# A change to a kernel

A Trainium2 kernel in raw Bass. Each change is traced through the code before it is run; then its result is given, and at the end why.

## The inputs

From the reference program:

~~~python
kernel_name = 'mk_adaln_attn_ffn_d1_seqx_r4_091a1c'
~~~

The reference program's inputs, by name, type and shape:

~~~text
x: float32 [32, 64, 1024]
itok_B_8_3872: int32 [32]
itok_B_0_15: int32 [32]
L0_cond_log_dt: float32 [64]
L0_cond_C: float32 [64, 64, 2]
L0_cond_log_A_real: float32 [64, 64]
L0_cond_A_imag: float32 [64, 64]
L0_cond_D: float32 [64]
L0_attn_Wq: float32 [1024, 1024]
L0_attn_Wk: float32 [256, 1024]
L0_attn_Wv: float32 [256, 1024]
L0_attn_Wo: float32 [1024, 1024]
L0_cond2_weights: float32 [16, 64, 64]
L0_ffn_W_base: float32 [1024, 1024]
L0_ffn_gate_W: float32 [8, 1024]
L0_ffn_A: float32 [8, 8, 1024]
L0_ffn_B: float32 [8, 1024, 8]
~~~

## The kernel

This version passes the check below. Parts that the changes do not touch are left out, as marked.

~~~python
from contextlib import ExitStack
import concourse.bass as bass
import numpy as np
from concourse import mybir
F32 = mybir.dt.float32
F32R = mybir.dt.float32r
I32 = mybir.dt.int32
U32 = mybir.dt.uint32
ALU = mybir.AluOpType
ACT = mybir.ActivationFunctionType
AX_X = mybir.AxisListType.X
P = 128
NB, S, L = 32, 64, 1024
TOK = NB * S
NJ = L // P
NMODE = 64
HD, NKV, REP = 32, 8, 4
NG = NKV // 4
NQT = NG * REP
NPAIR = NB // 2
# ... lines 21 to 23 left out
JOINT = [(0, 256), (256, 676), (676, NBASE)]
NCOND = 16
SCALING = 2.0
HB = 32
# ... lines 28 to 40 left out
CONSTS = {}
def _layout(*fields):
    at = 0
    for name, n in fields:
        CONSTS[name] = (at, n)
        at += n
    return at
NCONST = _layout(("ident", P), ("cos", S), ("sin", S), ("causal", S), ("pos", NJ), ("step", HB),
                 ("off", 3), ("off_rad", 3), ("half_pi", 1), ("chan", 1), ("iota8", NE))
def constants():
    t = np.zeros((P, NCONST), np.float32)
    def put(name, v):
        at, n = CONSTS[name]
        t[:, at:at + n] = v
    p = np.arange(P)
    put("ident", np.eye(P))
    inv_freq = (1.0 / np.float32(10000.0) ** (np.arange(0, HD, 2, dtype=np.float32) / HD)).astype(np.float32)
    freqs = np.outer(np.arange(S, dtype=np.float32), inv_freq).astype(np.float32)
    emb = np.concatenate([freqs, freqs], axis=-1)
    put("cos", np.cos(emb.astype(np.float64)).T[p % HD])
    sign = np.where(p % HD < HD // 2, -1.0, 1.0)[:, None]
    put("sin", sign * np.sin(emb.astype(np.float64)).T[p % HD])
# ... lines 63 to 75 left out
    return ap.unsqueeze(1).to_broadcast([ap.shape[0], n, ap.shape[1]])
def along(ap, n):
    return ap.unsqueeze(2).to_broadcast([ap.shape[0], ap.shape[1], n])
def build(nc, x_conv, x_nat, lens, cond, modes, d_skip,
          w_qk, w_v, w_o, w_cond, w_ffn, w_b, consts, out):
    ctx = ExitStack()
    with ctx:
        def sb(name, shape, dt=F32, stack=ctx):
            return stack.enter_context(nc.sbuf_tensor(name, shape, dt))
        def signal(name):
            return ctx.enter_context(nc.semaphore(name))
        def signals(name, ring):
            return [signal(f"{name}{i}") for i in range(ring)]
# ... lines 89 to 95 stand in the diff
        def C(name):
            at, n = CONSTS[name]
            return cst[:, at:at + n]
        s12 = ExitStack()
        y = [sb(f"y_{n}", [P, NJ, NB, S], F32R, s12) for n in ("hi", "lo")]
        WR = 3
        wraw = sb("wraw", [P, WR, NJ * P], F32, s12)
        wsp = [sb(f"w12_{n}", [P, WR, NJ * P], F32R, s12) for n in ("hi", "lo")]
        s1 = ExitStack()
        TR = 3
        toep = sb("toep", [P, TR, L], F32, s1)
        XH, XR = 2, 4
        xc = sb("xc", [P, XR, XH, NJ * NB], F32, s1)
# ... lines 109 to 126 left out
        rc = sb("rc", [P, RR, 512], F32, s2)
        rf = sb("rf", [P, RR, 512], F32, s2)
        SR = 3
        stg = [sb(f"stg_{n}", [P, SR, 512], F32R, s2) for n in ("hi", "lo")]
        s2.close()
        s12.close()
        s3 = ExitStack()
        wo = [sb(f"wo_{n}", [P, NQT, L], F32R, s3) for n in ("hi", "lo")]
        WS3 = 4
        wstage3 = sb("wstage3", [P, WS3, L], F32, s3)
        ot = [sb(f"ot_{n}", [P, 2, NQT, 2, S], F32R, s3) for n in ("hi", "lo")]
        xr = sb("xr", [P, 3, L], F32, s3)
        def k_slot(n):
# ... lines 140 to 161 stand in the diff
        xf_late = sb("xf_1", [P, 2, NJ, P], F32R, s4)
        WB_EARLY = 6
        wb_late = [sb(f"wb_{t}", [P, 2, NBASE], F32R, s4) for t in range(WB_EARLY, NJ)]
        NH = NE * RANK
        bexp_hi = sb("bexp_hi", [2 * NH, L], F32R, s4)
        bexp_lo = sb("bexp_lo", [2 * NH, L], F32R, s4)
        bexp_raw = sb("bexp_raw", [2 * NH, L], F32, s4)
        gt = sb("gt", [P, 8, NE], F32, s4)
        gi = sb("gi", [P, NE], U32, s4)
        gs = sb("gs", [P, 8], F32, s4)
        hw = sb("hw", [P, 2, NH], F32, s4)
        ht = sb("ht", [2 * NH, P], F32R, s4)
        late = 2 * L + 2 * NJ * P + 2 * (NJ - WB_EARLY) * NBASE + 3 * L + 10 * NE + 2 * NH + P
        sb("rest_of_wo", [P, 2 * NQT * L - late], F32, s4)
        WS4 = 3
        wstage4 = sb("wstage4", [P, WS4, NBASE], F32, s4)
        sb("ot_and_xr", [P, (WS3 * L + 4 * NQT * 2 * S + 3 * L) - WS4 * NBASE], F32, s4)
        x1 = [sb(f"x1_{n}", [P, L], F32, s4) for n in (0, 1)] + x1_late
        xf = [sb("xf_0", [P, 2, NJ, P], F32R, s4), xf_late]
        wb = [sb(f"wb_{t}", [P, 2, NBASE], F32R, s4) for t in range(WB_EARLY)] + wb_late
        s4.close()
        ld_cst, ld_prm, ld_len, ld_d = signal("ld_cst"), signal("ld_prm"), signal("ld_len"), signal("ld_d")
        ld_cond, ld_cmix = signal("ld_cond"), signal("ld_cmix")
        st_zero, st_k = signal("st_zero"), signals("st_k", 2)
        ld_toep, ld_xc = signals("ld_toep", TR), signals("ld_xc", XR)
# ... lines 187 to 193 stand in the diff
        a_set, v_set, v_rho, v_ang, v_cs = [signal(n) for n in (
            "a_set", "v_set", "v_rho", "v_ang", "v_cs")]
        g_zero, v_cidx, v_len, v_valid = [signal(n) for n in (
            "g_zero", "v_cidx", "v_len", "v_valid")]
        g_mag, a_mag, v_ph, v_round, a_sin, v_tab = [signal(n) for n in (
            "g_mag", "a_mag", "v_ph", "v_round", "a_sin", "v_tab")]
        pe_k, v_ke, v_k = [signal(n) for n in (
            "pe_k", "v_ke", "v_k")]
        pe_conv, v_mask, a_yhi, g_ylo = [signal(n) for n in (
# ... lines 203 to 225 stand in the diff
        PASSES = ((0, 0), (0, 1), (1, 0))
        names64 = ("dt", "ar", "rho", "rho32", "th", "k", "r", "vr", "v32", "e1", "tanh", "sh", "ch",
                   "cm1", "nr", "ni", "den", "t0", "t1", "t2", "gr", "gi", "cr", "ci")
        def M(name):
            return t64[:, names64.index(name), :]
        LOGDT, LOGA, AIM, CRE, CIM = (prm[:, i, :] for i in range(5))
        def load_parameters(sp):
            for half in (slice(0, NMODE), slice(NMODE, P)):
                sp.dma_start(prm[half, :, :], modes).then_inc(ld_prm, 16)
            sp.dma_start(cst[:], consts).then_inc(ld_cst, 16)
            sp.dma_start(d_row[:], d_skip.rearrange("(a h) -> a h", a=1)).then_inc(ld_d, 16)
            sp.dma_start(len_i[:], lens.partition_broadcast(P)).then_inc(ld_len, 16)
# ... lines 238 to 262 left out
        def exponents(gp, g):
            if 2 * g > 0:
                gp.wait_ge(v_tab, 2 * g)
            hs = slice(g * HGRP, (g + 1) * HGRP)
# ... lines 267 to 280 left out
        def phase_rates(v):
# ... lines 282 to 287 left out
            chain(v, v.tensor_scalar(M("k"), M("k"), ROUND, None, ALU.subtract))
# ... lines 289 to 293 left out
            chain(v, v.tensor_scalar(M("t1"), M("t0"), ROUND, None, ALU.subtract))
            v.scalar_tensor_tensor(M("v32"), M("vr"), float(HB), M("t1"), ALU.mult, ALU.subtract).then_inc(v_ang, 1)
            v.wait_ge(v_ang, 1)
        def phases(v, g):
            hs = slice(g * HGRP, (g + 1) * HGRP)
# ... lines 299 to 302 left out
            for i, part in enumerate((0, 0, 1)):
                v.tensor_scalar(rn[:, i, :], ph[:, part, :], C("off")[:, i:i + 1], ROUND, ALU.add, ALU.add).then_inc(v_ph, 1)
            v.wait_ge(v_ph, 5 * g + 5)
            for i, part in enumerate((0, 0, 1)):
                v.scalar_tensor_tensor(rn[:, i, :], rn[:, i, :], ROUND, ph[:, part, :],
                                                    ALU.subtract, ALU.subtract).then_inc(v_round, 1)
        def first_tables(v):
# ... lines 310 to 327 left out
            chain(v, v.tensor_tensor(M("gi"), M("t2"), M("k"), ALU.subtract))
# ... lines 329 to 334 left out
            v.tensor_tensor(M("cr"), M("t0"), M("t1"), ALU.subtract)
            chain(v, v.tensor_tensor(M("ci"), M("t2"), M("k"), ALU.add))
        def tables(v, g):
            hs = slice(g * HGRP, (g + 1) * HGRP)
# ... lines 339 to 342 left out
            chain(v, v.tensor_tensor(rn[:, 0, :], rn[:, 0, :], rn[:, 1, :], ALU.subtract))
# ... lines 344 to 348 left out
        def kernels_pe(pe, g):
# ... lines 350 to 352 left out
            for h in range(HGRP):
                cols = slice(h * HB, (h + 1) * HB)
                mm = pe.matmul(ps[0:HB, 4 + g % 2, cols], ltab[:, cols], rtab[:, cols], start=True, stop=True)
            mm.then_inc(pe_k, 1)
        def kernels_out(v, g):
# ... lines 358 to 360 left out
            v.tensor_copy(ksb[:, g % 2, :], ps[0:HB, 4 + g % 2, 0:GC]).then_inc(v_ke, 1)
# ... lines 362 to 372 left out
        def conv_loads(sp):
# ... lines 374 to 379 left out
            for h in range(S):
# ... lines 381 to 388 left out
                sp.dma_start(toep[:, h % TR, :], bass.AP(kpad, h * (KROW + 1), [[1, P], [1, L]])).then_inc(ld_toep[h % TR], 16)
# ... lines 390 to 392 left out
        def convolve(pe, h):
# ... lines 394 to 400 left out
            for d in range(NJ):
                mm = pe.matmul(ps[:, n % 4, i * 256 + d * NB:(i + 1) * 256], toep[:, h % TR, d * P:(d + 1) * P],
                               xc[:, (h // XH) % XR, h % XH, 0:(NJ - d) * NB], start=(d == 0), stop=(d == NJ - 1))
            mm.then_inc(pe_conv, 1)
# ... lines 405 to 410 left out
        def conv_masks(v):
# ... lines 412 to 420 left out
            for n in range(S // 2):
# ... lines 422 to 431 left out
                v.tensor_tensor(ym[:, n % 2, :, :], bank(n % 4).rearrange("p (i c) -> p i c", i=2),
# ... lines 433 to 435 left out
        def y_pair(part, n, i):
            return y[part][:, :, :, 2 * n + i]
        def ym_pair(n, i):
            return ym[:, n % 2, i, :].rearrange("p (j b) -> p j b", b=NB)
        def conv_hi(act):
# ... lines 441 to 444 left out
            for n in range(S // 2):
# ... lines 446 to 450 left out
                act.activation(y_pair(0, n, 0), ym_pair(n, 0), ACT.Copy)
                act.activation(y_pair(0, n, 1), ym_pair(n, 1), ACT.Copy).then_inc(a_yhi, 1)
        def conv_lo(gp):
# ... lines 454 to 456 left out
            for n in range(S // 2):
# ... lines 458 to 461 left out
                gp.tensor_tensor(y_pair(1, n, 0), ym_pair(n, 0), y_pair(0, n, 0).bitcast(F32), ALU.subtract)
                gp.tensor_tensor(y_pair(1, n, 1), ym_pair(n, 1), y_pair(0, n, 1).bitcast(F32), ALU.subtract).then_inc(g_ylo, 1)
        NU = NG + NQT
        def w_slot(m):
            return slice(0, 2) if m < 0 else slice((m + 2) % WR, (m + 2) % WR + 1)
# ... lines 467 to 478 left out
        def weight_hi(act, m):
            w_loaded(act, m)
            if w_users(m) > 0:
                act.wait_ge(pe_unit, w_users(m))
            act.activation(wsp[0][:, w_slot(m), :], wraw[:, w_slot(m), :], ACT.Copy).then_inc(a_whi, 1)
        def weight_lo(gp, m):
            gp.wait_ge(a_whi, m + 2)
            gp.tensor_tensor(wsp[1][:, w_slot(m), :], wraw[:, w_slot(m), :],
                                        wsp[0][:, w_slot(m), :].bitcast(F32), ALU.subtract).then_inc(g_wlo, 1)
        NVB = TOK // P // 2
        A, Z = NU - 2, NU - 1
        ORDER = [(m, g) for m in range(A) for g in range(4)] + \
                [(A, 0), (Z, 0), (A, 1), (A, 2), (A, 3), (Z, 1), (Z, 2), (Z, 3)]
        N_Z0, N_A3 = ORDER.index((Z, 0)), ORDER.index((A, 3))
        def next_weights(n):
            return Z if n == 4 * A - 2 else n // 4 + 1 if n % 4 == 0 and n // 4 + 1 < Z else None
        def qkv_transfers(sp):
# ... lines 496 to 506 stand in the diff
                    load_weights(sp, i // 4 + WR)
                if (m, g) == (NG + 1, 0):
                    for last in range(NVB + 4 * NG, NVB + 4 * NG + SR):
                        sp.wait_ge(st_stg[last % SR], 16 * 2 * (last // SR + 1))
                    load_kv(sp, 0)
                    load_kv(sp, 1)
                if (m, g) == (Z, 3):
                    sp.wait_ge(pe_unit, NU + 1)
                    load_q(sp, 1)
                    for t in range(WS3):
                        load_w3(sp, t)
                sp.wait_ge(a_rhi, i + 1)
                sp.wait_ge(v_rlo, i + 1)
                for part in range(2):
                    src = stg[part][:, n % SR, :]
                    if m < NG:
                        sp.dma_start(k_dram[part][m, :, g * 512:(g + 1) * 512], src.bitcast(F32)).then_inc(st_stg[n % SR], 16)
                    else:
                        sp.dma_start(q_dram[part][8 * g:8 * g + 8, :, m - NG, :].rearrange("b p s -> p b s"), src.rearrange("p (b s) -> p b s", s=S).bitcast(F32)).then_inc(st_stg[n % SR], 16)
                if (m, g) == (Z, 0):
                    for last in range(n - SR + 1, n + 1):
                        sp.wait_ge(st_stg[last % SR], 16 * 2 * (last // SR + 1))
                    sp.wait_ge(a_whi, NU + 1)
                    sp.wait_ge(g_wlo, NU + 1)
                    sp.wait_ge(pe_unit, NU - 1)
# ... lines 532 to 535 left out
            for t in range(WS3, NQT):
# ... lines 537 to 540 left out
            for n in range(NVB + 4 * NU - SR, NVB + 4 * NU):
                sp.wait_ge(st_stg[n % SR], 16 * 2 * (n // SR + 1))
        def qkv_matmuls(pe):
# ... lines 544 to 551 left out
            for n in range(NVB):
                for t in range(2):
                    tok = slice((2 * n + t) * P, (2 * n + t + 1) * P)
                    for j in range(NJ):
                        for a, b in PASSES:
                            mm = pe.matmul(ps[:, n, t * 256:(t + 1) * 256], yt[a][:, j, tok], wv[b][:, j, :],
                                           start=(j == 0 and a + b == 0), stop=(j == NJ - 1 and a == 1))
                mm.then_inc(pe_v, 1) if n < NVB - 1 else mm.then_inc(pe_unit, 1)
            for m, g in ORDER:
                if g == 0:
                    pe.wait_ge(a_whi, m + 2)
                    pe.wait_ge(g_wlo, m + 2)
                if (m, g) == (Z, 1):
# ... lines 565 to 571 stand in the diff
                for j in range(NJ):
                    for a, b in PASSES:
                        mm = pe.matmul(ps[:, 4 * (m % 2) + g, :], w[a][:, j, :], yt[b][:, j, g * 512:(g + 1) * 512],
                                       start=(j == 0 and a + b == 0), stop=(j == NJ - 1 and a == 1))
                mm.then_inc(pe_m, 1) if g < 3 else mm.then_inc(pe_unit, 1)
        def v_ready(eng, n):
            if n < NVB - 1:
                eng.wait_ge(pe_v, n + 1)
            else:
                eng.wait_ge(pe_unit, 1)
        def m_ready(eng, n):
            m, g = ORDER[n]
            if g < 3:
                if sum(other < 3 for _, other in ORDER[:n + 1]) > 0:
                    eng.wait_ge(pe_m, sum(other < 3 for _, other in ORDER[:n + 1]))
            else:
                eng.wait_ge(pe_unit, m + 2)
        def staging_free(eng, n):
            if n >= SR:
                eng.wait_ge(st_stg[(n - SR) % SR], 16 * 2 * ((n - SR) // SR + 1))
        def qkv_hi(act):
            act.wait_ge(g_ylo, S // 2)
# ... lines 594 to 600 stand in the diff
                act.wait_ge(g_rsum, n + 1)
                staging_free(act, NVB + n)
                act.activation(stg[0][:, (NVB + n) % SR, :], rf[:, n % RR, :], ACT.Copy).then_inc(a_rhi, 1)
                if n == N_Z0 + 1:
# ... lines 605 to 617 stand in the diff
                v.wait_ge(a_rhi, n + 1)
                v.tensor_tensor(stg[1][:, s, :], rf[:, n % RR, :], stg[0][:, s, :].bitcast(F32), ALU.subtract).then_inc(v_rlo, 1)
            for n in range(4 * NU):
                m, g = ORDER[n]
                m_ready(v, n)
                if n + 1 - RR > 0:
                    v.wait_ge(g_rsum, n + 1 - RR)
                acc = bank(4 * (m % 2) + g)
                v.stream_shuffle(rot[:, n % RR, :], acc, swap).then_inc(v_rot, 1)
                v.tensor_tensor(rc[:, n % RR, :].rearrange("p (b s) -> p b s", s=S),
                                            acc.rearrange("p (b s) -> p b s", s=S), across(C("cos"), 8), ALU.mult).then_inc(v_rcos, 1)
                if 1 <= n <= N_Z0:
                    rope_lo(n - 1)
                if n == N_A3 + 1:
                    sums(v, 0)
                if N_Z0 <= n < 4 * NU - 1:
                    rope_lo(n)
                if n == N_Z0:
                    v.wait_ge(a_whi, NU + 1)
                    v.wait_ge(g_wlo, NU + 1)
                    v.wait_ge(pe_unit, NU - 1)
                    v.memset(k_bd[0][:].bitcast(F32), 0.0).then_inc(v_zero3, 1)
                if n == N_A3:
                    scale_and_max(v, 0)
            scale_and_max(v, 1)
            rope_lo(4 * NU - 1)
        def qkv_rope_sin(gp):
            for n in range(4 * NU):
                if next_weights(n) is not None:
                    weight_lo(gp, next_weights(n))
                gp.wait_ge(v_rot, n + 1)
                r = rot[:, n % RR, :].rearrange("p (b s) -> p b s", s=S)
                gp.tensor_tensor(r, r, across(C("sin"), 8), ALU.mult).then_inc(g_rsin, 1)
                gp.wait_ge(g_rsin, n + 1)
                gp.wait_ge(v_rcos, n + 1)
                if n + 1 - RR > 0:
# ... lines 654 to 669 stand in the diff
        W4_TILES = {NUNIT: (0, 1, 2), NUNIT + 1: (3, 4, 5)}
        WO_TILES = {0: (0, 1), 1: (2, 3), 2: (4, 5, 6, 7)}
        WO_GP = (1, 3, 5)
        WO_AFTER_MAX, WO_AFTER_NORM = {2: (3,), 3: (5,)}, {1: (1,)}
        def wo_split(eng, t):
            eng.wait_ge(a_w3, t + 1)
            if sum(n not in WO_GP for n in range(t + 1)) > 0:
                eng.wait_ge(v_w3, sum(n not in WO_GP for n in range(t + 1)))
            if sum(n in WO_GP for n in range(t + 1)) > 0:
                eng.wait_ge(g_w3, sum(n in WO_GP for n in range(t + 1)))
        def wo_lo(eng, t):
            eng.wait_ge(a_w3, t + 1)
            ins = eng.tensor_tensor(wo[1][:, t, :], wstage3[:, t % WS3, :], wo[0][:, t, :].bitcast(F32), ALU.subtract)
            ins.then_inc(g_w3 if t in WO_GP else v_w3, 1)
# ... lines 684 to 696 stand in the diff
            for part in range(2):
                sp.dma_start(q_sb[i % 2][:, part, :, :, :].bitcast(F32), q_dram[part][2 * i:2 * i + 2].rearrange("b p t s -> p b t s")).then_inc(ld_q[i % 2], 16)
# ... lines 699 to 709 stand in the diff
                    act.wait_ge(pe_s, 2 * (i - 2) + 2)
            for part in range(2):
                for g in range(4):
# ... lines 713 to 731 stand in the diff
        def load_residual(sp, i):
            if i >= 3:
                sp.wait_ge(st_x1[(i - 3) % 3], 16 * ((i - 3) // 3 + 1))
            sp.dma_start(xr[:, i % 3, :], x_nat[i * P:(i + 1) * P, :]).then_inc(ld_x[i % 3], 16)
        def attention_transfers(sp):
            for i in range(NPAIR):
                if 1 <= i < NPAIR - 2:
                    load_q(sp, i + 2)
                if i + 3 < NPAIR:
                    load_kv(sp, i + 3)
                if i >= 1:
                    if i == NPAIR - 1:
# ... lines 744 to 749 left out
                    if i + 1 < NPAIR:
# ... lines 751 to 753 left out
            store_x1(sp, NPAIR - 1)
        def scores(pe, u):
            i, b = u // 2, u % 2
            pe.wait_ge(ld_q[i % 2], 16 * 2 * (i // 2 + 1))
            pe.wait_ge(a_kbd, 8 * (i + 1))
            if u > 0:
                pe.wait_ge(v_sc, u)
            pe.wait_ge(v_rcos, ORDER.index((A, 1)) + 1)
            for G in range(NG):
                for rp in range(2):
                    for a, c in PASSES:
                        mm = pe.matmul(ps[:, G, rp * 256:(rp + 1) * 256],
                                       q_sb[i % 2][:, a, b, G * REP + 2 * rp:G * REP + 2 * rp + 2, :],
                                       k_bd[i % 2][:, c, b, G, :], start=(a + c == 0), stop=(a == 1))
            mm.then_inc(pe_s, 1)
# ... lines 769 to 775 stand in the diff
                        at = G * 512 + rp * 256 + pair * P
                        mm = pe.transpose(ps[:, 2 + G, pair * 256 + rp * P:pair * 256 + (rp + 1) * P],
                                          sc[:, u % 2, at:at + P], C("ident"))
# ... lines 779 to 797 stand in the diff
                pe.wait_ge(a_othi, 2 * i + 2)
                pe.wait_ge(v_otlo, 2 * i + 2)
            if quarter % 2 == 0:
                if 2 * (i - 1) + n + 1 > 0:
                    pe.wait_ge(v_x1, 2 * (i - 1) + n + 1)
            for t in tiles:
                wo_split(pe, t)
                for a, c in PASSES:
                    mm = pe.matmul(ps[:, 6 + n, :], ot[a][:, i % 2, t, :, :], wo[c][:, t, n * 512:(n + 1) * 512],
                                   start=(t == 0 and a + c == 0), stop=(t == NQT - 1 and a == 1))
            mm.then_inc(pe_y, 1)
        def attention_matmuls(pe):
            scores(pe, 1)
            pe.wait_ge(v_rcos, 4 * NU)
            for w in HALF_SLOTS:
# ... lines 813 to 819 left out
                for part in (values, scores) if w < 2 else (scores, values):
                    u = w if part is values else w + 2
                    if u < NUNIT:
                        part(pe, u)
# ... lines 824 to 827 left out
        def scale_and_max(v, u):
            v.wait_ge(pe_s, u + 1)
            if u - 1 > 0:
                v.wait_ge(pe_t, u - 1)
            v.scalar_tensor_tensor(sc_groups(u), ps[:, 0:2, :].rearrange("p a (g k) -> p (a g) k", k=S),
# ... lines 833 to 835 left out
        def subtract_max(gp, u):
            gp.wait_ge(v_max, u + 1)
            gp.tensor_tensor(sc_groups(u), sc_groups(u), along(stat[:, u % 2, 0, :], S), ALU.subtract).then_inc(g_sub, 1)
# ... lines 839 to 843 left out
            v.tensor_reduce(stat[:, u % 2, 1, :], sc_groups(u), AX_X, ALU.add).then_inc(v_sum, 1)
            v.wait_ge(v_sum, u + 1)
            v.reciprocal(stat[:, u % 2, 2, :], stat[:, u % 2, 1, :]).then_inc(v_rec, 1)
        def normalise(gp, u):
            gp.wait_ge(v_rec, u + 1)
            gp.tensor_tensor(sc_groups(u), sc_groups(u), along(stat[:, u % 2, 2, :], S), ALU.mult).then_inc(g_prob, 1)
        def attention_softmax(v):
            for w in HALF_SLOTS:
                if w == 4:
                    v.wait_ge(ld_cond, 16)
                    for b in range(2):
                        r = slice(b * S, (b + 1) * S)
# ... lines 856 to 864 stand in the diff
                    i, n = (w - 1) // 2 - 1, (w - 1) % 2
                    v.wait_ge(pe_y, 4 * i + 2 * n + 2)
                    v.wait_ge(ld_x[i % 3], 16 * (i // 3 + 1))
                    x = xr[:, i % 3, n * 512:(n + 1) * 512]
                    v.tensor_tensor(x, bank(6 + n), x, ALU.add).then_inc(v_x1, 1)
                for t in W4_TILES.get(w, ()):
                    w4_lo(v, t)
                if w == NUNIT + 1:
                    xf_lo(v, 0)
                if w == 2:
                    wo_lo(v, 4)
                    wo_lo(v, 6)
                    wo_lo(v, 7)
                if w + 1 < NUNIT:
# ... lines 879 to 887 stand in the diff
                    scale_and_max(v, w + 2)
            i = NPAIR - 1
            v.wait_ge(pe_y, 4 * i + 4)
            x = xr[:, i % 3, 512:]
            v.tensor_tensor(x, bank(7), x, ALU.add).then_inc(v_x1, 1)
        def attention_scale(gp):
            for u in range(1, NUNIT):
                if u > 1:
                    subtract_max(gp, u)
                for t in WO_AFTER_MAX.get(u, ()):
                    wo_lo(gp, t)
                if u == 6:
                    zero_3(gp, mix)
                if 8 <= u < 8 + NPAIR:
                    gp.wait_ge(v_cidx, 2)
                    i = u - 8
                    gp.indirect_dma_start(craw[:, i, :], None, w_cond.rearrange("n c d -> (n c) d"),
                                          bass.IndirectOffsetOnAxis(ap=cidx[:, i:i + 1], axis=0))\
                      .then_inc(ld_cmix, 16)
                normalise(gp, u)
                for t in WO_AFTER_NORM.get(u, ()):
                    wo_lo(gp, t)
# ... lines 910 to 916 stand in the diff
                    act.wait_ge(v_rlo, 4 * NU)
                if 0 <= w < NUNIT:
# ... lines 919 to 940 stand in the diff
                if 0 <= w < NUNIT:
                    i = w // 2
# ... lines 943 to 954 stand in the diff
            if i >= 4:
                sp.wait_ge(st_out[(i - 4) % 4], 16 * ((i - 4) // 4 + 1))
            if i >= NPAIR - 3:
                sp.wait_ge(st_x1[i % 3], 16 * (i // 3 + 1))
            sp.dma_start(x1[i % 4][:], x1_dram[i * P:(i + 1) * P, :]).then_inc(ld_x1[i % 4], 16)
        def load_w4(sp, t):
            if t < WS4:
                wo_split(sp, NQT - 1)
            if t - WS4 + 1 > 0:
                sp.wait_ge(a_w4, t - WS4 + 1)
            if t - WS4 + 1 > 0:
                sp.wait_ge(v_w4, t - WS4 + 1)
            sp.dma_start(wstage4[:, t % WS4, :], w_ffn[:, t, :]).then_inc(ld_w4[t % WS4], 16)
        def ffn_transfers(sp):
            for t in range(WB_EARLY, WB_EARLY + 1):
                load_w4(sp, t)
            sp.wait_ge(pe_y, 4 * NPAIR)
# ... lines 972 to 975 left out
            for i in range(NPAIR + 1):
                if i + 2 < NPAIR:
                    load_x1(sp, i + 2)
                if 1 <= i < NPAIR:
# ... lines 980 to 982 left out
            for piece, (lo, hi) in enumerate(JOINT):
                sp.wait_ge(v_out, 3 * (NPAIR - 1) + piece + 1)
                cols = slice(max(lo - NPROJ, 0), hi - NPROJ)
                sp.dma_start(out[(NPAIR - 1) * P:, cols], x1[(NPAIR - 1) % 4][:, cols]).then_inc(st_last, 16)
            for i in range(NPAIR - 4, NPAIR - 1):
                sp.wait_ge(st_out[i % 4], 16 * (i // 4 + 1))
            sp.wait_ge(st_last, 16 * 3)
        def mix_channels(pe, i):
            pe.wait_ge(ld_x1[i % 4], 16 * (i // 4 + 1))
            pe.wait_ge(a_mix, 2)
            pe.wait_ge(v_sc, NUNIT)
            for half in range(2):
# ... lines 995 to 1001 left out
                for t in range(4):
                    at = (half * 4 + t) * P
                    mm = pe.matmul(ps[:, half, t * P:(t + 1) * P], x1[i % 4][:, at:at + P], mix[:, i, :],
                                   start=True, stop=True)
                mm.then_inc(pe_mix, 1)
        def joint_bank(i, piece):
            return ps[:, 2 + 3 * (i % 2) + piece, :]
        def own_experts(i):
            lo, hi = JOINT[0]
            return joint_bank(i, 0)[:, hi:hi + hi - NPROJ]
        def joint(pe, i, half):
            pe.wait_ge(a_xfhi, 2 * i + half + 1)
            pe.wait_ge(v_xflo, 2 * i + half + 1)
            if half == 0:
                if 3 * (i - 1) > 0:
                    pe.wait_ge(v_out, 3 * (i - 1))
                if i == 1:
                    pe.wait_ge(v_x1, 2 * NPAIR)
            tiles = range(half * 4, half * 4 + 4)
            if i == NPAIR - 1 and half == 1:
# ... lines 1022 to 1024 left out
            for t, pieces in order:
                pe.wait_ge(a_w4, t + 1)
                pe.wait_ge(v_w4, t + 1)
                for a, c in PASSES:
                    for piece in pieces:
                        lo, hi = JOINT[piece]
                        mm = pe.matmul(joint_bank(i, piece)[:, 0:hi - lo], xf[i % 2][:, a, t, :], wb[t][:, c, lo:hi],
                                       start=(t == 0 and a + c == 0), stop=(piece == 0 and t == NJ - 1 and a == 1))
                if t == NJ - 1 and pieces[0] == 0:
                    mm.then_inc(pe_f, 1)
        turned_h = ps[0:2 * NH, 1, 0:P]
        def turn_h(pe, i):
            pe.wait_ge(v_h, i + 1)
            pe.wait_ge(v_xflo, min(2 * (i + 2), 2 * NPAIR))
# ... lines 1039 to 1041 left out
        def experts(pe, i):
            pe.wait_ge(a_hthi, i + 1)
            pe.wait_ge(v_htlo, i + 1)
            for piece, (lo, hi) in enumerate(JOINT):
                col = slice(max(lo - NPROJ, 0), hi - NPROJ)
                dst = joint_bank(i, piece)[:, 0:hi - lo] if piece else own_experts(i)
                pe.matmul(dst, ht[:], bexp_hi[:, col], start=(piece == 0), stop=False)
                mm = pe.matmul(dst, ht[:], bexp_lo[:, col], start=False, stop=True)
                mm.then_inc(pe_out, 1)
        def ffn_matmuls(pe):
            for i in range(NPAIR + 1):
                if i < NPAIR:
# ... lines 1054 to 1056 left out
                if i + 1 < NPAIR:
# ... lines 1058 to 1062 left out
                if i < NPAIR:
                    joint(pe, i, 1)
        def xf_hi(act, i):
            if i - 1 > 0:
                act.wait_ge(pe_f, i - 1)
            for half in range(2):
                act.wait_ge(pe_mix, 2 * i + half + 1)
                act.activation(xf[i % 2][:, 0, half * 4:half * 4 + 4, :],
                                           bank(half).rearrange("p (t q) -> p t q", q=P), ACT.Copy).then_inc(a_xfhi, 1)
        def w4_hi(act, t):
            act.wait_ge(ld_w4[t % WS4], 16 * (t // WS4 + 1))
            act.activation(wb[t][:, 0, :], wstage4[:, t % WS4, :], ACT.Copy).then_inc(a_w4, 1)
        def w4_lo(v, t):
            v.wait_ge(a_w4, t + 1)
            v.tensor_tensor(wb[t][:, 1, :], wstage4[:, t % WS4, :], wb[t][:, 0, :].bitcast(F32),
                                      ALU.subtract).then_inc(v_w4, 1)
        def ffn_hi(act):
            act.wait_ge(pe_y, 4 * NPAIR)
# ... lines 1081 to 1083 left out
            act.activation(bexp_hi[:], bexp_raw[:], ACT.Copy).then_inc(a_p4, 1)
            for i in range(NPAIR + 1):
                if i >= 1:
# ... lines 1087 to 1093 left out
                    act.activation(ht[:], turned_h, ACT.Copy).then_inc(a_hthi, 1)
                if i + 1 < NPAIR:
                    xf_hi(act, i + 1)
        def ffn_expert_lo(gp):
            gp.wait_ge(a_p4, 1)
            gp.tensor_tensor(bexp_lo[:], bexp_raw[:], bexp_hi[:].bitcast(F32), ALU.subtract).then_inc(g_p4, 1)
# ... lines 1100 to 1134 left out
        def xf_lo(v, i):
            for half in range(2):
                v.wait_ge(a_xfhi, 2 * i + half + 1)
                dst, hi = (xf[i % 2][:, part, half * 4:half * 4 + 4, :] for part in (1, 0))
                v.tensor_tensor(dst, bank(half).rearrange("p (t q) -> p t q", q=P), hi.bitcast(F32),
                                            ALU.subtract).then_inc(v_xflo, 1)
        def ffn_gates(v):
            for t in range(WB_EARLY, NJ):
                w4_lo(v, t)
            for i in range(NPAIR + 1):
                if i >= 1:
                    gate(v, i - 1)
                    v.wait_ge(a_hthi, i)
                    v.tensor_tensor(ht[NH:, :], turned_h[NH:, :], ht[NH:, :].bitcast(F32), ALU.subtract).then_inc(v_htlo, 1)
                if i + 1 < NPAIR:
                    xf_lo(v, i + 1)
                if i >= 1:
                    v.wait_ge(v_base, i)
                    for piece, (lo, hi) in enumerate(JOINT):
                        v.wait_ge(pe_out, 3 * (i - 1) + piece + 1)
                        x = x1[(i - 1) % 4][:, max(lo - NPROJ, 0):hi - NPROJ]
                        total = joint_bank(i - 1, piece)[:, 0:hi - lo] if piece else own_experts(i - 1)
# ... lines 1157 to 1194 left out
def _layouts(i):
    def head_rows(w, heads):
        return w.reshape(-1, HD, L)[heads].reshape(-1, L)
# ... lines 1198 to 1200 left out
    q_heads = np.array([(4 * G + g) * REP + r for G in range(NG) for r in range(REP) for g in range(4)])
    wqk = np.concatenate([i["L0_attn_Wk"], head_rows(i["L0_attn_Wq"], q_heads)])
    wo = i["L0_attn_Wo"].reshape(L, -1, HD)[:, q_heads].reshape(L, NQT, P)
    ffn = np.concatenate([i["L0_ffn_gate_W"], i["L0_ffn_A"].reshape(NE * RANK, L), i["L0_ffn_W_base"]])
    return [
        x.reshape(NB, S, NJ, P)[..., ::-1].transpose(3, 1, 2, 0).reshape(P, S, NJ * NB),
        x.reshape(TOK, L),
# ... lines 1208 to 1211 left out
        wqk.reshape(NG + NQT, P, NJ, P).transpose(0, 3, 2, 1).reshape(NG + NQT, P, NJ * P),
# ... lines 1213 to 1219 left out
def kernel(**inputs):
# ... lines 1221 to 1224 left out
    for n, a in enumerate(_layouts({k: np.asarray(v) for k, v in inputs.items()})):
        a = np.ascontiguousarray(a)
        arrays[f"in_{n}_dram"] = a
        args.append(nc.dram_tensor(f"in_{n}_dram", a.shape, mybir.dt.from_np(a.dtype), kind="ExternalInput").ap())
    out = nc.dram_tensor("out_dram", (TOK, L), F32, kind="ExternalOutput").ap()
# ... lines 1230 to 1232 left out
~~~

## The check

Each version is built for the chip and then run in the instruction-level simulator with its race detector on. The run must end, and the outputs must be finite and agree with the reference within bounds. A version can fail by a data race, a semaphore race, a deadlock, NaN or inf, wrong values, a read of memory that it has not written, or a refusal by the build. The simulator fills memory that was never written with NaN and refuses most reads of bytes that still belong to an earlier tile.

## Change 1, to the kernel above

~~~diff
--- before.py
+++ after.py
@@ -89,7 +89,7 @@
         kpad = nc.dram_tensor("kpad", [S, KROW + 1], F32, kind="Internal")
         k_dram = [nc.dram_tensor(f"k_{n}", [NG, P, TOK], F32, kind="Internal").ap() for n in ("hi", "lo")]
         q_dram = [nc.dram_tensor(f"q_{n}", [NB, P, NQT, S], F32, kind="Internal").ap() for n in ("hi", "lo")]
-        v_dram = [nc.dram_tensor(f"v_{n}", [TOK, NKV * HD], F32, kind="Internal").ap() for n in ("hi", "lo")]
+        v_dram = nc.dram_tensor("v_rows", [TOK, NKV * HD], F32, kind="Internal").ap()
         x1_dram = nc.dram_tensor("x1_scratch", [TOK, L], F32, kind="Internal").ap()
         ps = ctx.enter_context(nc.psum_tensor("ps", [P, 8, 512], F32))
         cst = sb("cst", [P, NCONST])
@@ -140,22 +140,22 @@
             return sb(f"kbd_{n}", [P, 2, 2, NG, 4 * S], F32R, s3)
         def q_slot(n):
             return sb(f"q_{n}", [P, 2, 2, NQT, S], F32R, s3)
-        def v_slot(n):
-            return sb(f"vbd_{n}", [P, 2, 2, NG, 2, P], F32R, s3)
         k_1, q_1 = k_slot(1), q_slot(1)
         craw = sb("craw", [P, NPAIR, S], F32, s3)
         q_0, k_0 = q_slot(0), k_slot(0)
         sc = sb("sc", [P, 2, 1024], F32, s3)
-        v_0, v_1 = v_slot(0), v_slot(1)
-        q_sb, k_bd, v_bd = (q_0, q_1), (k_0, k_1), (v_0, v_1)
-        pt = [sb(f"pt_{n}", [P, 1024], F32R, s3) for n in ("hi", "lo")]
+        sb("rest_of_weights_and_rot", [P, 4096], F32, s3)
+        q_sb, k_bd = (q_0, q_1), (k_0, k_1)
+        pt = sb("pt", [P, 1024], F32, s3)
+        sb("rest_of_rf", [P, 1024], F32, s3)
         mix = sb("mix", [P, NPAIR, P], F32, s3)
         sb("rest_of_stg", [P, (2 * SR * 512) - NPAIR * P], F32, s3)
         stat = sb("stat", [P, 2, 3, 16], F32, s3)
         cidx_i = sb("cidx_i", [P, NB], I32, s3)
         cidx = sb("cidx", [P, NPAIR], U32, s3)
         kc = sb("kc", [P, 2, 2, NG, P], F32R, s3)
-        vc = sb("vc", [P, 2, 2, 2, NKV * HD], F32R, s3)
+        VR = 4
+        vc = sb("vc", [P, VR, 2, NKV * HD], F32, s3)
         s3.close()
         s4 = ExitStack()
         x1_late = [sb(f"x1_{n}", [P, L], F32, s4) for n in (2, 3)]
@@ -187,7 +187,7 @@
         ld_w = signals("ld_w", WR)
         st_stg = signals("st_stg", SR)
         ld_w3, ld_q, ld_k = signals("ld_w3", WS3), signals("ld_q", 2), signals("ld_k", 2)
-        ld_v, ld_x = signals("ld_v", 2), signals("ld_x", 3)
+        ld_v, ld_x = signals("ld_v", VR), signals("ld_x", 3)
         st_x1, st_last = signals("st_x1", 3), signal("st_last")
         ld_w4, ld_p4 = signals("ld_w4", WS4), signal("ld_p4")
         ld_x1, st_out = signals("ld_x1", 4), signals("st_out", 4)
@@ -203,23 +203,22 @@
             "pe_conv", "v_mask", "a_yhi", "g_ylo")]
         a_whi, g_wlo, pe_unit = [signal(n) for n in (
             "a_whi", "g_wlo", "pe_unit")]
-        pe_v, a_vhi, v_vlo = [signal(n) for n in (
-            "pe_v", "a_vhi", "v_vlo")]
+        pe_v, a_v = signal("pe_v"), signal("a_v")
         pe_m, v_rot, v_rcos, g_rsin, g_rsum, a_rhi, v_rlo = [signal(n) for n in (
             "pe_m", "v_rot", "v_rcos", "g_rsin", "g_rsum", "a_rhi", "v_rlo")]
         v_zero3, g_zero3, a_w3, v_w3, g_w3 = [signal(n) for n in (
             "v_zero3", "g_zero3", "a_w3", "v_w3", "g_w3")]
         pe_s, v_sc, v_max, g_sub, a_exp, v_sum, v_rec, g_prob = [signal(n) for n in (
             "pe_s", "v_sc", "v_max", "g_sub", "a_exp", "v_sum", "v_rec", "g_prob")]
-        pe_t, a_pthi, v_ptlo, pe_o, a_othi, v_otlo, pe_y, v_x1 = [signal(n) for n in (
-            "pe_t", "a_pthi", "v_ptlo", "pe_o", "a_othi", "v_otlo", "pe_y", "v_x1")]
+        pe_t, a_pt, v_pt, pe_o, a_othi, v_otlo, pe_y, v_x1 = [signal(n) for n in (
+            "pe_t", "a_pt", "v_pt", "pe_o", "a_othi", "v_otlo", "pe_y", "v_x1")]
         a_p4, g_p4, a_w4, v_w4 = [signal(n) for n in (
             "a_p4", "g_p4", "a_w4", "v_w4")]
         pe_mix, a_xfhi, v_xflo = [signal(n) for n in (
             "pe_mix", "a_xfhi", "v_xflo")]
         pe_f, v_gate, a_gate, v_h, pe_ht, a_hthi, v_htlo, pe_out, v_out = [signal(n) for n in (
             "pe_f", "v_gate", "a_gate", "v_h", "pe_ht", "a_hthi", "v_htlo", "pe_out", "v_out")]
-        a_mix, a_kbd, a_vbd = signal("a_mix"), signal("a_kbd"), signal("a_vbd")
+        a_mix, a_kbd = signal("a_mix"), signal("a_kbd")
         v_wts, v_base = signal("v_wts"), signal("v_base")
         def bank(n):
             return ps[:, n, :]
@@ -496,11 +495,10 @@
             load_weights(sp, 1)
             load_weights(sp, 2)
             for n in range(NVB):
-                sp.wait_ge(a_vhi, n + 1)
-                sp.wait_ge(v_vlo, n + 1)
-                for part in range(2):
-                    dst = v_dram[part][2 * n * P:(2 * n + 2) * P, :].rearrange("(t p) d -> p t d", p=P)
-                    sp.dma_start(dst, stg[part][:, n % SR, :].rearrange("p (t d) -> p t d", t=2).bitcast(F32)).then_inc(st_stg[n % SR], 16)
+                sp.wait_ge(a_v, n + 1)
+                for t in range(2):
+                    tok = slice((2 * n + t) * P, (2 * n + t + 1) * P)
+                    sp.dma_start(v_dram[tok, :], stg[0][:, n % SR, t * 256:(t + 1) * 256].bitcast(F32)).then_inc(st_stg[n % SR], 16)
             for i, (m, g) in enumerate(ORDER):
                 n = NVB + i
                 if i % 4 == 0 and i // 4 + WR < NU:
@@ -565,7 +563,7 @@
                     scores(pe, 0)
                 w = [x[:, w_slot(m).start, :].rearrange("p (j d) -> p j d", j=NJ) for x in wsp]
                 if m < 2:
-                    pe.wait_ge(v_vlo, 4 * m + g + 1)
+                    pe.wait_ge(a_v, 4 * m + g + 1)
                 else:
                     if 4 * (m - 2) + g + 1 > 0:
                         pe.wait_ge(v_rcos, 4 * (m - 2) + g + 1)
@@ -594,7 +592,7 @@
             for n in range(NVB):
                 v_ready(act, n)
                 staging_free(act, n)
-                act.activation(stg[0][:, n % SR, :], bank(n), ACT.Copy).then_inc(a_vhi, 1)
+                act.activation(stg[0][:, n % SR, :].bitcast(F32), bank(n), ACT.Copy).then_inc(a_v, 1)
             for n in range(4 * NU):
                 if next_weights(n) is not None:
                     weight_hi(act, next_weights(n))
@@ -605,13 +603,7 @@
                     place_k(act, 0)
                 if n == N_A3:
                     exponentials(act, 0)
-                if n == N_A3 + 1:
-                    place_v(act, 0)
         def qkv_rope(v):
-            for n in range(NVB):
-                v.wait_ge(a_vhi, n + 1)
-                v.tensor_tensor(stg[1][:, n % SR, :], bank(n), stg[0][:, n % SR, :].bitcast(F32),
-                                           ALU.subtract).then_inc(v_vlo, 1)
             swap = [(i + HD // 2) % HD for i in range(HD)]
             def rope_lo(n):
                 s = (NVB + n) % SR
@@ -654,16 +646,12 @@
                     gp.wait_ge(v_rlo, n + 1 - RR)
                 gp.tensor_tensor(rf[:, n % RR, :], rot[:, n % RR, :], rc[:, n % RR, :], ALU.add).then_inc(g_rsum, 1)
                 if n == N_A3:
-                    gp.wait_ge(pe_unit, NU)
-                    zero_3(gp, v_bd[0])
                     subtract_max(gp, 0)
                 if n == N_A3 + 1:
                     normalise(gp, 0)
             subtract_max(gp, 1)
             gp.wait_ge(pe_unit, NU + 1)
             zero_3(gp, k_bd[1])
-            gp.wait_ge(g_rsum, 4 * NU)
-            zero_3(gp, v_bd[1])
         NUNIT = 2 * NPAIR
         HALF_SLOTS = range(NUNIT + 2)
         INV_SQRT = 1.0 / float(np.sqrt(HD))
@@ -684,13 +672,13 @@
         def load_kv(sp, i):
             if 8 * (i - 1) > 0:
                 sp.wait_ge(a_kbd, 8 * (i - 1))
-            if 4 * (i - 1) > 0:
-                sp.wait_ge(a_vbd, 4 * (i - 1))
+            if i >= VR:
+                sp.wait_ge(pe_o, 2 * (i - VR) + 2)
             for part in range(2):
                 sp.dma_start(kc[:, i % 2, part, :, :].bitcast(F32), k_dram[part][:, :, i * P:(i + 1) * P].rearrange("t p k -> p t k")).then_inc(ld_k[i % 2], 16)
-            for part in range(2):
-                for x in range(2):
-                    sp.dma_start(vc[x * S:(x + 1) * S, i % 2, part, :, :].bitcast(F32), v_dram[part][i * P:(i + 1) * P, :].rearrange("(b k) c -> k b c", b=2)).then_inc(ld_v[i % 2], 16)
+            for x in range(2):
+                sp.dma_start(vc[x * S:(x + 1) * S, i % VR, :, :],
+                             v_dram[i * P:(i + 1) * P, :].rearrange("(b k) c -> k b c", b=2)).then_inc(ld_v[i % VR], 16)
         def load_q(sp, i):
             if 2 * (i - 2) + 2 > 0:
                 sp.wait_ge(pe_s, 2 * (i - 2) + 2)
@@ -699,11 +687,16 @@
         def load_w3(sp, t):
             if t >= WS3:
                 wo_split(sp, t - WS3)
-            sp.dma_start(wstage3[:, t % WS3, :], w_o[:, t, :]).then_inc(ld_w3[t % WS3], 16)
+            x, rep = t // REP, t % REP
+            for G in range(NG):
+                for pair in range(2):
+                    c, g = G * 2 + pair, pair * 2 + x
+                    sp.dma_start(wstage3[c * HD:(c + 1) * HD, t % WS3, :],
+                                 w_o[g * HD:(g + 1) * HD, G * REP + rep, :]).then_inc(ld_w3[t % WS3], 16)
         def zero_3(gp, tensor):
             gp.memset(tensor[:].bitcast(F32), 0.0).then_inc(g_zero3, 1)
         def place_k(act, i):
-            act.wait_ge(v_zero3, 1) if i == 0 else act.wait_ge(g_zero3, 2)
+            act.wait_ge(v_zero3, 1) if i == 0 else act.wait_ge(g_zero3, 1)
             act.wait_ge(ld_k[i % 2], 16 * 2 * (i // 2 + 1))
             if i >= 2:
                 if 2 * (i - 2) + 2 > 0:
@@ -713,19 +706,6 @@
                     rows = slice(g * HD, (g + 1) * HD)
                     act.activation(k_bd[i % 2][rows, part, :, :, g * S:(g + 1) * S].rearrange("p b t k -> p t b k"),
                                               kc[rows, i % 2, part, :, :].rearrange("p t (b k) -> p t b k", b=2), ACT.Copy).then_inc(a_kbd, 1)
-        def place_v(act, i):
-            act.wait_ge(g_zero3, 1 if i == 0 else 3)
-            act.wait_ge(ld_v[i % 2], 16 * 4 * (i // 2 + 1))
-            if i >= 2:
-                if 2 * (i - 2) + 2 > 0:
-                    act.wait_ge(pe_o, 2 * (i - 2) + 2)
-            for part in range(2):
-                for x in range(2):
-                    rows = slice(x * S, (x + 1) * S)
-                    slot = v_bd[i % 2][rows, part, :, :, :, :].rearrange("p b t m c -> p (b t) (m c)")
-                    dst = bass.AP(slot.tensor, slot.offset + x * HD, [list(slot.ap[0]), [2 * P, 2 * NG], [P + 64, 2], [1, HD]])
-                    src = vc[rows, i % 2, part, :, :].rearrange("p b (t m c) -> p (b t) m c", t=NG, m=2)
-                    act.activation(dst, src[:, :, :, x * HD:(x + 1) * HD], ACT.Copy).then_inc(a_vbd, 1)
         def store_x1(sp, i):
             sp.wait_ge(v_x1, 2 * i + 2)
             sp.dma_start(x1_dram[i * P:(i + 1) * P, :], xr[:, i % 3, :]).then_inc(st_x1[i % 3], 16)
@@ -769,7 +749,8 @@
         def turn_probs(pe, u):
             pe.wait_ge(g_prob, u + 1)
             if u > 0:
-                pe.wait_ge(v_ptlo, u)
+                pe.wait_ge(a_pt, u)
+                pe.wait_ge(v_pt, u)
             for G in range(NG):
                 for rp in range(2):
                     for pair in range(2):
@@ -779,19 +760,27 @@
             mm.then_inc(pe_t, 1)
         def values(pe, u):
             i, b = u // 2, u % 2
-            pe.wait_ge(a_vbd, 4 * (i + 1))
-            pe.wait_ge(a_pthi, u + 1)
-            pe.wait_ge(v_ptlo, u + 1)
-            if u - 1 > 0:
+            pe.wait_ge(ld_v[i % VR], 16 * 2 * (i // VR + 1))
+            if u > 1:
+                pe.wait_ge(a_othi, u - 1)
                 pe.wait_ge(v_otlo, u - 1)
             for G in range(NG):
+                if G == 0:
+                    pe.wait_ge(a_pt, u + 1)
+                else:
+                    pe.wait_ge(v_pt, u + 1)
                 for pair in range(2):
-                    for a, c in PASSES:
+                    for x in range(2):
+                        c, rows = G * 2 + pair, slice(x * S, (x + 1) * S)
+                        head = (G * 4 + pair * 2 + x) * HD
                         at = G * 512 + pair * 256
-                        mm = pe.matmul(ps[:, 4 + u % 2, G * 256:(G + 1) * 256], v_bd[i % 2][:, c, b, G, pair, :],
-                                       pt[a][:, at:at + 256], start=(pair == 0 and a + c == 0),
-                                       stop=(pair == 1 and a == 1))
+                        mm = pe.matmul(ps[c * HD:(c + 1) * HD, 4 + x, u % 2 * 256:(u % 2 + 1) * 256],
+                                       vc[rows, i % VR, b, head:head + HD], pt[rows, at:at + 256], start=True, stop=True)
             mm.then_inc(pe_o, 1)
+        def o_banks(u):
+            return ps[:, 4:6, u % 2 * 256:(u % 2 + 1) * 256].rearrange("p x (r q) -> p x r q", q=S)
+        def o_heads(part, u):
+            return ot[part][:, u // 2 % 2, :, u % 2, :].rearrange("p (x r) q -> p x r q", x=2)
         def project(pe, i, quarter):
             n, tiles = quarter // 2, range(quarter % 2 * 4, quarter % 2 * 4 + 4)
             if quarter == 0:
@@ -856,9 +845,10 @@
                         v.tensor_scalar(cidx[r, :], cidx_i[r, b::2], float(S), C("chan")[r, :],
                                                     ALU.mult, ALU.add).then_inc(v_cidx, 1)
                 if 0 <= w < NUNIT:
-                    v.wait_ge(a_pthi, w + 1)
-                    v.tensor_tensor(pt[1][:], ps[:, 2:4, :].rearrange("p a c -> p (a c)"),
-                                                pt[0][:].bitcast(F32), ALU.subtract).then_inc(v_ptlo, 1)
+                    v.wait_ge(pe_t, w + 1)
+                    if w > 0:
+                        v.wait_ge(pe_o, w)
+                    v.tensor_copy(pt[:, 512:], bank(3)).then_inc(v_pt, 1)
                 if w == 1:
                     wo_lo(v, 2)
                 if w >= 3:
@@ -879,9 +869,7 @@
                     sums(v, w + 1)
                 if w < NUNIT:
                     v.wait_ge(a_othi, w + 1)
-                    v.tensor_tensor(ot[1][:, (w // 2) % 2, :, w % 2, :],
-                                                bank(4 + w % 2).rearrange("p (t q) -> p t q", q=S),
-                                                ot[0][:, (w // 2) % 2, :, w % 2, :].bitcast(F32), ALU.subtract).then_inc(v_otlo, 1)
+                    v.tensor_tensor(o_heads(1, w), o_banks(w), o_heads(0, w).bitcast(F32), ALU.subtract).then_inc(v_otlo, 1)
                 if w == 0:
                     wo_lo(v, 0)
                 if w + 2 < NUNIT:
@@ -910,7 +898,7 @@
         def attention_hi(act):
             def wo_hi(w):
                 for t in WO_TILES[w]:
-                    act.wait_ge(ld_w3[t % WS3], 16 * (t // WS3 + 1))
+                    act.wait_ge(ld_w3[t % WS3], 16 * 4 * (t // WS3 + 1))
                     act.activation(wo[0][:, t, :], wstage3[:, t % WS3, :], ACT.Copy).then_inc(a_w3, 1)
             for w in HALF_SLOTS:
                 if w == 0:
@@ -919,22 +907,20 @@
                     act.wait_ge(pe_t, w + 1)
                     if w > 0:
                         act.wait_ge(pe_o, w)
-                    act.activation(pt[0][:], ps[:, 2:4, :].rearrange("p a c -> p (a c)"), ACT.Copy).then_inc(a_pthi, 1)
+                    act.activation(pt[:, 0:512], bank(2), ACT.Copy).then_inc(a_pt, 1)
                 if w in (1, 2):
                     wo_hi(w)
                 if w + 1 < NUNIT:
                     exponentials(act, w + 1)
                 if w == 0:
                     place_k(act, 1)
-                if w == 1:
-                    place_v(act, 1)
                 for t in W4_TILES.get(w, ()):
                     w4_hi(act, t)
                 if w == NUNIT:
                     xf_hi(act, 0)
                 if w == 8 + NPAIR:
                     act.wait_ge(ld_cmix, 16 * NPAIR)
-                    act.wait_ge(g_zero3, 4)
+                    act.wait_ge(g_zero3, 2)
                     for b in range(2):
                         r = slice(b * S, (b + 1) * S)
                         act.activation(mix[r, :, b * S:(b + 1) * S], craw[r, :, :], ACT.Copy).then_inc(a_mix, 1)
@@ -943,12 +929,9 @@
                     act.wait_ge(pe_o, w + 1)
                     if 4 * (i - 1) > 0:
                         act.wait_ge(pe_y, 4 * (i - 1))
-                    act.activation(ot[0][:, i % 2, :, w % 2, :],
-                                               bank(4 + w % 2).rearrange("p (t q) -> p t q", q=S), ACT.Copy).then_inc(a_othi, 1)
+                    act.activation(o_heads(0, w), o_banks(w), ACT.Copy).then_inc(a_othi, 1)
                 if w == 0:
                     wo_hi(w)
-                if w >= 2 and w % 2 == 0 and (w + 2) // 2 < NPAIR:
-                    place_v(act, (w + 2) // 2)
                 if w % 2 == 1 and (w + 3) // 2 < NPAIR:
                     place_k(act, (w + 3) // 2)
         def load_x1(sp, i):
~~~

### Trace

1. Hunks in order.
- `v_dram` becomes one F32 tensor `[2048, 256]`.
- s3: `v_bd` gone, two pads added, `pt` one F32 `[128, 1024]`, `vc` F32 `[128, 4, 2, 256]` with `VR = 4`.
- `ld_v` has 4 semaphores; `a_v`, `a_pt`, `v_pt` come in; `v_vlo`, `a_vbd` go.
- V stores: two DMAs per `n` from `stg[0]` on `st_stg`.
- `qkv_matmuls` waits on `a_v`; `qkv_hi` writes `stg[0]` as F32.
- `place_v`, the V-low loop and both `zero_3(gp, v_bd[..])` are removed.
- `load_kv`: waits `pe_o`, slot `i % 4`. `load_w3`: four DMAs of 32 partitions.
- `place_k` and the `mix` copy: `g_zero3` thresholds 1 and 2.
- `turn_probs` waits `a_pt`, `v_pt`. `values`: new matmuls into banks 4 and 5, column half `u % 2`.
- `o_banks`, `o_heads` feed the ScalarE and VectorE evacuations. `pt` is filled half by ScalarE (bank 2), half by VectorE (bank 3).

2. Space and aliases, in words per partition. Old: `v_0`, `v_1` 2·2·2·2·128 = 2048 each, `pt` 2·1024, total 6144. New: 4096 + 1024 + 1024 = 6144. `vc` old 2·2·2·256 = 2048, new 4·2·256 = 2048. `pt` starts where `pt_hi` did, and ScalarE's `wait_ge(v_rlo, 4 * NU)` stays in front of its first write. VectorE's write of `pt[:, 512:]` follows `wait_ge(pe_t, 1)` after its own rope loop; the s2 shapes under those bytes are left out.

3. V staging. NVB = 2048/128/2 = 8. Each `n` issues two DMAs, so `st_stg[n % 3]` still gains 32 per use, which matches `16 * 2 * (..+1)`. Bank `4m+g` for m < 2 has ScalarE as its only V reader, and `a_v >= 4m+g+1` covers it. Does VectorE's `rope_lo(0)` write `stg[1]` slot 8 % 3 = 2 too early without the removed waits? No V DMA reads `stg[1]` now, and `v.wait_ge(a_rhi, n + 1)` remains.

4. `g_zero3`. Increments left: `k_bd[1]` (1), `mix` (2). `place_k(1)` waits 1, the `mix` copy waits 2; both are right. The removed `gp.wait_ge(pe_unit, NU)` guarded only `v_bd[0]`; `subtract_max` keeps `v_max`.

5. `vc` ring. `load_kv(0)`, `(1)` follow the `st_stg` waits that cover all V stores. Slot reuse: i = 4 waits `pe_o >= 2`, units 0 and 1 of pair 0; i = 15 waits 24, pair 11 = units 22, 23. Two DMAs per load give 32 per use; `values` waits `32·(i//4+1)`, so i = 15 needs 128 on `ld_v[3]` after loads 3, 7, 11, 15. A later load on a slot waits for `pe_o` of the earlier use, so no threshold is ambiguous. The call `load_kv(sp, 2)` lies in lines left out.

6. `ld_w3`: 4 DMAs = 64 per tile, and `wo_hi` waits `64·(t//4+1)`. Tile t = x·4+rep, partitions c = 2G+pair take old tile `G*4+rep`, rows g = 2·pair+x. `values` puts head 4G+2·pair+x on partitions c·32 of bank 4+x, columns (r, q); `o_heads` splits t as (x r). The mapping agrees.

7. Operands of `values`. `lhsT` is `vc[rows, ...]`, 64 partitions by 32 columns, starting at 0 or 64; `pt[rows, at:at+256]` starts on the same partition; the output starts at 0, 32, 64 or 96. The Trainium skill, "TensorE: Matmul & The Clock Gate", allows tile positions at those four starts. Row tile x = 0 writes bank 4 and x = 1 bank 5, so the two row tiles never share a bank. Each matmul has `start=True, stop=True`, so cleared bits harm no open group. All four c and both x are written before `o_banks` is read.

8. `pt` and banks 2, 3. ScalarE waits `pe_t >= w+1`, `pe_o >= w`; VectorE has the same two waits. They read different banks. `turn_probs(u)` waits `a_pt >= u` and `v_pt >= u`, both readers of unit u−1. `values` waits `a_pt >= u+1` for G = 0 and `v_pt >= u+1` for G = 1. This part closes.

9. Banks 4 and 5. In the old code unit u owned bank `4 + u % 2`, so unit w's readers and unit w+1's matmuls were on different banks, and waiting for unit u−2 sufficed. Now every unit writes both banks on all 128 partitions, and only the column half alternates. The Trainium skill, "PSUM — Partial Sum Buffer", states that two engines on one bank and quadrant collide even at disjoint columns. Are the reads of `o_banks(w)` ordered before `values(w+1)`? The explicit waits are `a_othi >= u - 1` and `v_otlo >= u - 1`, under `if u > 1`. With u = w+1 these cover unit w−1 only, and u = 1 has none.

10. Indirect ordering of VectorE's read. The G = 1 matmuls wait `v_pt >= u+1`. That copy stands in slot w+1, after the `v_otlo` instruction of slot w on VectorE's FIFO queue, so at best G = 1 is held. The G = 0 matmuls (c = 0, 1, partitions 0 to 63, banks 4 and 5) wait only `a_pt >= u+1`. Unit 0 by hand: ScalarE copies `o_banks(0)` and raises `a_othi` to 1, runs `wo_hi(0)`, then in slot 1 waits `pe_t >= 2`, `pe_o >= 1` and raises `a_pt` to 2. VectorE waits `a_othi >= 1`, then reads `ps[:, 4:6, 0:256]` on all partitions. TensorE in `values(1)` passes `a_pt >= 2` and writes `ps[0:32, 4, 256:512]`.

11. Does `turn_probs(1)` close the chain? It waits `g_prob >= 2`, `a_pt >= 1`, `v_pt >= 1`. `g_prob` 2 follows `v_rec >= 2` from `sums(v, 1)`, printed in slot 0 before the `v_otlo` instruction; `v_pt` 1 is earlier still. `scores` runs after `values` for w < 2. For w ≥ 2, `scores(w+2)` comes first and waits `v_sc >= w+2`, raised by `scale_and_max(v, w+1)` in slot w−1, which is printed after the `v_otlo` instruction of unit w−1. So from unit 2 to 29 the readers of unit w−1 are covered through `v_sc`. That cover is absent for `values(1)`, and for units 30 and 31, where `scores` is skipped since w+2 ≥ 32.

12. `project` waits `v_otlo >= 2i+2` at quarter 0; its call sites in lines 813 to 819 and 824 to 827 are left out. For i = 0 it needs `v_otlo` 2, which needs `values(1)` done, so it cannot precede `values(1)`. No printed wait in front of the G = 0 matmuls of `values(1)` depends on `v_otlo >= 1`. VectorE's read of banks 4 and 5, columns 0 to 255, and TensorE's write of the same banks and quadrants 0 and 1, columns 256 to 511, are unordered.

13. Weighing. Counts, mappings, space and operand starts close in steps 2 to 8. The fault found is the bank conflict of steps 9 to 12: the `v_otlo` read of `o_banks(0)` against the first matmuls of `values(1)`, with no semaphore path between them, and likely again at unit 31. The bytes differ, so values may survive where the detector compares addresses only. The forecast is a data race reported as a PSUM bank conflict early in the attention phase.

Verdict before the run: it fails with a data race (chance of passing: 22 in 100).

### Result

The version failed with a data race.

~~~text
PsumBankConflict: PSUM bank conflict (core 0): PE WRITE(ps) and the earlier DVE READ(ps) both use PSUM bank 4, partitions 0-31, and nothing orders them: the earlier instruction is DVE instruction #322 and engine PE is only synchronized with DVE instructions through #321.
Prior Instruction I-3050 : DVE TensorTensor wait:S[a_othi]>=1 out=[dt.float32r@ot_lo_set:[[2048, 128], [128, 8], [1, 64]]] in=[dt.float32@ps_set+2048:[[4096, 128], [512, 2], [1, 256]], dt.float32@ot_hi_set:[[2048, 128], [128, 8], [1, 64]]] op=AluOpType.subtract  update:S[v_otlo]++1
Current Instruction I-6494 :  PE Matmult wait:S[a_pt]>=2 out=[dt.float32@ps_set+2304:[[4096, 32], [1, 256]]] in=[dt.float32@pt_set:[[1024, 64], [1, 256]], dt.float32@vc_set+256:[[2048, 64], [1, 32]]] start_tensor_calc=True stop_tensor_calc=True tile_size=(64, 32) tile_position=(0, 0) 
~~~

## Trying a fix

Steps 9 to 12 found it. I-3050 is unit 0's `v_otlo` subtract, DVE instruction #322; I-6494 is the first G = 0 matmul of `values(1)`, bank 4, partitions 0-31, held by `a_pt >= 2`. `values(u)` must wait for unit u-1's readers.

~~~diff
--- before.py
+++ after.py
@@ -762,7 +762,7 @@
             i, b = u // 2, u % 2
             pe.wait_ge(ld_v[i % VR], 16 * 2 * (i // VR + 1))
-            if u > 1:
-                pe.wait_ge(a_othi, u - 1)
-                pe.wait_ge(v_otlo, u - 1)
+            if u > 0:
+                pe.wait_ge(a_othi, u)
+                pe.wait_ge(v_otlo, u)
             for G in range(NG):
                 if G == 0:
~~~

Count u covers unit u-1's reads of banks 4 and 5, including before units 1, 30 and 31. The new risk is deadlock. For units 2 to 29 `scores(u + 2)` already waits on `v_sc` behind the same `v_otlo`; unit 1's chain through slot 0 needs nothing from `values(1)`; units 30 and 31 likely follow the same project schedule, which is left out. A second hidden fault remains possible, but passing is likelier. Chance of passing: 85 in 100.

The patched version passed the check.

The pass bears out that the waits on unit u−1 order the reads that the check reported, and it shows no deadlock in the schedule that the forecast partly guessed at. The patch cures the fault (the patched version was not run on a chip). The overlap of G = 0 matmuls with the previous unit's reads that it removes is the fault itself. The `a_othi` wait adds no order, since VectorE waits for it before each `v_otlo`. Whether units 30 and 31 raced was not tested alone.

## Why change 1 failed

The rule comes from the Trainium skill, "PSUM — Partial Sum Buffer": two engines on one bank and quadrant collide even at disjoint columns. In the earlier kernel `4 + u % 2` gave one bank per unit parity, so a wait for the unit before the previous one sufficed there. Its `pe.wait_ge(v_ptlo, u + 1)` in front of every matmul also stood behind the previous unit's `v_otlo`; the change kept such a wait, on `v_pt`, for G = 1 alone. On a chip an actual overlap raises an error status and can corrupt the read, by the same page (not run).

The trace in hindsight. Steps 9 and 10 decided it, and they named the pair in the message.

Step 11 agrees with the printed order for units 2 to 29, but the line of `scale_and_max` that raises `v_sc` is left out, so that part of the step rested on it. Steps 2, 5 and 12 also rested on left-out lines. The doubt in step 13 is settled: the detector compares bank and partitions, not only addresses. The step's guess about unit 31 stays open: the failing run stopped at `values(1)`, and the patched version orders every unit alike.

To carry over. When a change moves PSUM double-buffering from alternating banks to alternating column halves of the same banks, check that each unit's matmuls are ordered, by their own wait or through other semaphores, after every ScalarE and VectorE access of the unit just before it to the same bank and quadrant, including the first trips that a guard such as `if u > 1` skips.
